# A change to a kernel

A Trainium2 kernel in Tile for eight cores. Each change is traced through the code before it is run; then its result is given, and at the end why.

## The inputs

From the reference program:

~~~python
kernel_name = 'mk_xattn_ffn_d1_seqx_r8_1c924b'
~~~

The reference program's inputs, by name, type and shape, before any split over the cores:

~~~text
x: bfloat16 [128, 64, 128]
ctx_1024: bfloat16 [128, 64, 128]
L0_xattn_Wq: bfloat16 [128, 8]
L0_xattn_bq: bfloat16 [8]
L0_xattn_Wout: bfloat16 [128, 128]
L0_xattn_bout: bfloat16 [128]
L0_ffn_ln1_g: bfloat16 [128]
L0_ffn_ln1_b: bfloat16 [128]
L0_ffn_Wqkv: bfloat16 [128, 384]
L0_ffn_bqkv: bfloat16 [384]
L0_ffn_Wo: bfloat16 [128, 128]
L0_ffn_bo: bfloat16 [128]
L0_ffn_ln2_g: bfloat16 [128]
L0_ffn_ln2_b: bfloat16 [128]
L0_ffn_gate_w: bfloat16 [128, 8]
L0_ffn_W1: bfloat16 [8, 128, 512]
L0_ffn_b1: bfloat16 [8, 512]
L0_ffn_W2: bfloat16 [8, 512, 128]
L0_ffn_b2: bfloat16 [8, 128]
L0_ffn_rW1: bfloat16 [128, 512]
L0_ffn_rb1: bfloat16 [512]
L0_ffn_rW2: bfloat16 [512, 128]
L0_ffn_rb2: bfloat16 [128]
L0_ffn_coef_w: bfloat16 [128, 2]
L0_ffn_coef_b: bfloat16 [2]
~~~

## The kernel

This version passes the check below. Parts that the changes do not touch are left out, as marked.

~~~python
import numpy as np
import concourse.bass as bass
import concourse.tile as tile
from concourse import mybir
from concourse.alu_op_type import AluOpType as OP
from concourse.libnrt import PhysicalAddress, get_dma_mask_from_physical, logical_to_physical_core_id
ACT = mybir.ActivationFunctionType
F32 = mybir.dt.float32
BF = mybir.dt.bfloat16
F16 = mybir.dt.float16
I32 = mybir.dt.int32
AX = mybir.AxisListType
ET = mybir.EngineType
SHARD = ("core_a", "core_b", "hbm")
SC = float(8 ** -0.5)
def input_shard_spec():
    return {"x": (SHARD, None, None), "ctx_1024": (SHARD, None, None)}
def _consts():
    ident = np.eye(128, dtype=np.float32)
    cst = np.zeros((128, 64), np.float32)
    for p in range(128):
        cst[p, (p % 32) // 8] = 1.0
# ... lines 23 to 25 left out
        cst[p, 16] = 8.0 - p
        cst[p, 17] = 1e-5
        cst[p, 18] = 1e-10
        cst[p, 20 + (p % 32) // 8] = SC
        cst[p, 19] = -1.0 if p == 127 else 0.0
        cst[p, 24] = 0.0 if p == 127 else 1.0
        cst[p, 25] = 1.0 if p == 127 else 0.0
        cst[p, 26:33] = 64.0 * np.arange(1, 8)
        cst[p, 33:41] = p + 128.0 * np.arange(8)
        cst[p, 41:49] = 448.0 - 64.0 * np.arange(8)
        cst[p, 49:56] = np.arange(7)
    sel = np.zeros((128, 960 + 256), np.float16)
    sel[:, 0:960] = np.arange(960)
    sel[:, 960:1088] = np.triu(np.ones((128, 128)), 1)
    sel[:, 1088:1216] = ident
    return ident, cst, sel
def kernel(tc, ins, outs):
    nc = tc.nc
    out = outs[0]
    ident_np, cst_np, sel_np = _consts()
    ident_d = nc.inline_tensor(ident_np, name="ident_c")
    cst_d = nc.inline_tensor(cst_np, name="cst_c")
    sel_d = nc.inline_tensor(sel_np, name="sel_c")
    P = 128
    V, S, G, TE = nc.vector, nc.scalar, nc.gpsimd, nc.tensor
    with (
        tc.sbuf_pool(name="w", bufs=1) as wp,
        tc.sbuf_pool(name="s", bufs=1) as sp,
        tc.sbuf_pool(name="r", bufs=2) as rp,
        tc.psum_pool(name="ps", bufs=8) as pp,
    ):
        def T(shape, dt, name, pool=sp, tag=None):
            return pool.tile(shape, dt, name=name, tag=tag or name)
        def PS(shape=None, dt=F32):
            return pp.tile(shape or [128, 512], dt, name="ps", tag="ps")
        def mm(o, l, r, start=True, stop=True):
            TE.matmul(o, lhsT=l, rhs=r, start=start, stop=stop, skip_group_check=True)
        xs = [T([P, 4, P], BF, "xs%d" % h) for h in range(2)]
        cs = [T([P, 4, P], BF, "cs%d" % h) for h in range(2)]
        xv = ins["x"][:].rearrange("b l d -> (b l) d").rearrange("(h p t) d -> h p (t d)", h=2, p=P)
        cv = ins["ctx_1024"][:].rearrange("b l d -> (b l) d").rearrange("(h p t) d -> h p (t d)", h=2, p=P)
        ident = T([P, P], F32, "ident", wp)
        cst = T([P, 64], F32, "cst", wp)
        wbuf = T([P, 248], BF, "wbuf", wp)
        nc.scalar.dma_start(out=cst[:], in_=cst_d[:])
        nc.scalar.dma_start(out=ident[:], in_=ident_d[:])
        S.preload_act_table_set("natural_log_exp_and_others")
        G.memset(wbuf[:], 0.0)
        G.dma_start(out=wbuf[:, 120:128], in_=ins["L0_xattn_Wq"][:])
        for h in range(2):
            nc.sync.dma_start(out=xs[h][:].rearrange("p t d -> p (t d)"), in_=xv[h])
        for h in range(2):
            nc.sync.dma_start(out=cs[h][:].rearrange("p t d -> p (t d)"), in_=cv[h])
        w1 = T([P, 8, 512], BF, "w1", tag="qm1")
        w1r = T([P, 512], BF, "w1r", wp)
        nc.sync.dma_start(out=w1[:], in_=ins["L0_ffn_W1"][:].rearrange("e d f -> d e f"))
        nc.sync.dma_start(out=w1r[:], in_=ins["L0_ffn_rW1"][:])
        identb = T([P, P], BF, "identb", wp)
        G.tensor_copy(identb[:], ident[:])
        rows = T([16, P], BF, "rows", wp)
        off = {}
        r = 0
        for nm, k in [("L0_ffn_ln1_g", 1), ("L0_ffn_ln1_b", 1), ("L0_ffn_bqkv", 3), ("L0_ffn_ln2_g", 1), ("L0_ffn_ln2_b", 1)]:
            off[nm] = r
            nc.sync.dma_start(out=rows[r:r + k, :], in_=ins[nm][:].rearrange("(k d) -> k d", d=P))
            r += k
        nrow = r
        row1 = lambda nm: ins[nm][:].rearrange("(o d) -> o d", o=1)
        r1 = T([1, 272], BF, "r1", wp)
        nc.sync.dma_start(out=r1[:, 0:128], in_=row1("L0_xattn_bout"))
        nc.sync.dma_start(out=r1[:, 128:256], in_=row1("L0_ffn_bo"))
        nc.sync.dma_start(out=r1[:, 256:264], in_=row1("L0_xattn_bq"))
        wout = T([P, P], BF, "wout", wp)
        nc.sync.dma_start(out=wout[:], in_=ins["L0_xattn_Wout"][:])
        wqkv = T([P, 384], BF, "wqkv", wp)
        nc.sync.dma_start(out=wqkv[:], in_=ins["L0_ffn_Wqkv"][:])
        wo = T([P, P], BF, "wo", wp)
        nc.sync.dma_start(out=wo[:], in_=ins["L0_ffn_Wo"][:])
        gw = T([P, 10], BF, "gw", wp)
        nc.sync.dma_start(out=gw[:, 0:8], in_=ins["L0_ffn_gate_w"][:])
        nc.sync.dma_start(out=gw[:, 8:10], in_=ins["L0_ffn_coef_w"][:])
        cbr = T([1, 2], BF, "cbr", wp)
        nc.sync.dma_start(out=cbr[:], in_=row1("L0_ffn_coef_b"))
        b1 = T([1, 9, 512], BF, "b1", wp)
        nc.sync.dma_start(out=b1[:, 0:8], in_=ins["L0_ffn_b1"][:].rearrange("(o e) f -> o e f", o=1))
        nc.sync.dma_start(out=b1[:, 8], in_=row1("L0_ffn_rb1"))
        b2 = T([9, P], BF, "b2", wp)
        nc.sync.dma_start(out=b2[0:8, :], in_=ins["L0_ffn_b2"][:])
        nc.sync.dma_start(out=b2[8:9, :], in_=row1("L0_ffn_rb2"))
        w2 = T([P, 8, 4, P], BF, "w2", wp)
        w2r = T([P, 4, P], BF, "w2r", wp)
        sel = T([P, 1216], F16, "sel", wp)
        iota, tri, idh = sel[:, 0:960], sel[:, 960:1088], sel[:, 1088:1216]
        nov = [T([P, 9], F32, "nov%d" % h) for h in range(2)]
        z2b = [T([P, 4, P], BF, "z2b%d" % h) for h in range(2)]
        for h in range(2):
            G.memset(nov[h][:], 0.0)
            G.memset(z2b[h][:], 1.0)
        e127 = T([1, P], BF, "e127", wp)
        G.memset(e127[:], 0.0)
        G.memset(e127[:, 127:128], 1.0)
        onesv = T([P, 9], F32, "onesv", wp)
        G.memset(onesv[:], 1.0)
        ones = T([P, P], BF, "ones", wp)
        G.memset(ones[:], 1.0)
        mneg = [T([P, 2, 4, 32], F32, "mneg%d" % i) for i in range(2)]
        for i in range(2):
            G.memset(mneg[i][:], 0.0)
        vaug = [T([P, 4, 16, 17], BF, "vaug%d" % h) for h in range(2)]
        for h in range(2):
            G.memset(vaug[h][:, :, :, 16:17], 1.0)
        def warm(n, o=None, src=None):
            o = PS()[:] if o is None else o
            src = cT[:, 0:512] if src is None else src
            for _ in range(n):
                mm(o, src[:, 0:128], src[:, 0:o.shape[-1]])
        def stats(src, st, mv, t):
            V.bn_stats(st[:, t], src)
            V.bn_aggr(mv[:, t], st[:, t])
        D = {}
        def rsqrt(var_ap, name, n, scale=1.0, bias=17):
            ln = T([P, n], F32, name + "ln")
            S.activation(ln[:], var_ap, ACT.Ln, bias=cst[:, bias:bias + 1], scale=scale)
            rs = T([P, n], F32, name + "rs")
            D["lastrs"] = S.activation(rs[:], ln[:], ACT.Exp, scale=-0.5).ins
            return rs
        with tc.manual_schedule(engines={ET.PE}):
# ... lines 153 to 159 left out
            def load_t(h):
                pt = PS([P, 4, P], BF)
                for k in range(4):
                    TE.transpose(pt[:, k], cs[h][:, k], identb[:])
                S.copy(cT[:, 512 * h:512 * h + 512].rearrange("p (q t) -> p t q", t=4), pt[:])
            for h in range(2):
                for k in range(4):
                    stats(xs[h][:, k], st0, mv0, 4 * h + k)
                rs0 = rsqrt(mv0[:, 4 * h:4 * h + 4, 1], "a%d" % h, 4)
                for k in range(4):
                    t = 4 * h + k
                    (G if k == 3 else V).tensor_scalar(z0[:, t], xs[h][:, k], mv0[:, t, 0:1], rs0[:, k:k + 1], OP.subtract, OP.mult)
            xflat = xs[0][:].rearrange("p t d -> p (t d)")
            load_t(0)
# ... lines 174 to 178 left out
            for h in range(2):
                pt = PS([P, 4, P], BF)
                for k in range(4):
                    TE.transpose(pt[:, k], z0[:, 4 * h + k], identb[:])
                zv = zT[:, 512 * h:512 * h + 512].rearrange("p (q t) -> p t q", t=4)
                S.copy(zv[:, 0:2], pt[:, 0:2])
                V.tensor_copy(zv[:, 2:4], pt[:, 2:4])
                warm(1, src=xflat)
                for b in range(8 * h, 8 * h + 8):
                    mm(qps[:, 0:64], wbuf[:, 120 - 8 * b:248 - 8 * b], zT[:, 64 * b:64 * b + 64], b == 0, b == 15)
            kext = T([P, 3, 64], BF, "kext")
            qext = T([P, 2, 64], BF, "qext")
            V.tensor_copy(kext[:], kps[:, 0:64].unsqueeze(1).to_broadcast([P, 3, 64]))
            V.tensor_copy(qext[:], qps[:, 0:64].unsqueeze(1).to_broadcast([P, 2, 64]))
            kx = kext[:].rearrange("p a b -> p (a b)")
            qx = qext[:].rearrange("p a b -> p (a b)")
# ... lines 195 to 198 left out
            mine = T([P, 64], F32, "mine")
            V.tensor_scalar(mine[:], crp[:, 0:64], 1.0 / 1024, None, OP.mult)
            every = T([P, 8, 64], F32, "every")
            with tc.collective(replica_groups=[list(range(8))], shared_outs=[every[:]], sems=1) as cc:
                (recv,) = cc.sems
                inc = cc.remote_dma_broadcast_einops(every[:], mine[:], remote_sem=recv, repeat="R p f -> S p R f")
                cc.wait_inc(recv, inc, acquire=[every[:]])
            G.tensor_copy(w2[0:1, 0, 0, 0:1], every[0:1, 0, 0:1])
            G.tensor_copy(w2r[0:1, 0, 0:1], every[0:1, 0, 0:1])
            G.tensor_copy(sel[0:1, 0:1], every[0:1, 0, 0:1])
            nc.sync.dma_start(out=sel[:], in_=sel_d[:])
            nc.sync.dma_start(out=w2[:].rearrange("p e c d -> p e (c d)"), in_=ins["L0_ffn_W2"][:].rearrange("e (p c) d -> p e (c d)", c=4))
            nc.sync.dma_start(out=w2r[:].rearrange("p c d -> p (c d)"), in_=ins["L0_ffn_rW2"][:].rearrange("(p c) d -> p (c d)", c=4))
# ... lines 212 to 228 left out
            def col(nm, k=0):
                return cols[:, off[nm] + k:off[nm] + k + 1]
# ... lines 231 to 235 left out
            w1p = T([P, 9, 4, P], BF, "w1p", wp)
            def foldw(e0, e1, after=None):
                for e in range(e0, e1):
                    ps = PS()
                    mm(ps[:], fold[:], w1[:, e] if e < 8 else w1r[:], True, False)
                    mm(ps[:], e127[:], b1[:, e], False, True)
                    dst, src = w1p[:, e].rearrange("p c q -> p q c"), ps[:].rearrange("p (q c) -> p q c", c=4)
                    if after is None:
                        S.copy(dst, src)
                    else:
                        with tc.issue_after(after):
                            S.copy(dst, src)
# ... lines 248 to 304 left out
            def yadd(h):
                if h == 1:
                    with tc.issue_after(D["z1i"]):
                        return yadd_(h)
                return yadd_(h)
# ... lines 310 to 329 left out
            def xnt(h):
                ps = PS()
                for k in range(4):
                    TE.transpose(ps[:, 128 * k:128 * k + 128], D["z1", h][:, k], ident[:])
                S.activation(xnT[h][:].rearrange("p (b t i) -> p t b i", t=4, i=16), ps[:].rearrange("p (t b i) -> p t b i", t=4, i=16), ACT.Identity, bias=col("L0_ffn_ln1_b"), scale=col("L0_ffn_ln1_g"))
# ... lines 335 to 355 left out
            def vproj(h):
                ps = PS()
                for k in range(4):
                    mm(ps[:, 128 * k:128 * k + 128], xnT[h][:, 128 * k:128 * k + 128], wqkvf[:, 256:384])
                src = ps[:].rearrange("p (g d) -> p g d", d=8)
                va = vaug[h][:].rearrange("p t h e -> p (t h) e")
                S.copy(va[:, :, 0:8], src)
                V.tensor_sub(va[:, :, 8:16], src, va[:, :, 0:8])
            def s1(u):
                h = u // 2
                banks = [PS() for _ in range(4)]
                for t2 in range(2):
                    for bb in range(2):
                        for i in range(4):
                            rs = slice(32 * i, 32 * i + 32)
                            c0 = ((2 * u + t2) % 4) * 128 + bb * 64
                            mm(banks[i][64 * bb:64 * bb + 64, 256 * t2:256 * t2 + 256].rearrange("p (r k) -> p r k", r=4), qT[h][rs, c0:c0 + 64], km[h][rs, :, c0:c0 + 64])
                mn = mneg[u % 2]
                for i in range(4):
                    V.tensor_reduce(mn[:, :, i, 0:4], banks[i][:].rearrange("p (t r k) -> p t r k", t=2, r=4), AX.X, OP.max)
            def s2m(u):
                h = u // 2
                banks = [PS() for _ in range(4)]
                for t2 in range(2):
                    for bb in range(2):
                        for i in range(4):
                            rs = slice(32 * i, 32 * i + 32)
                            c0 = ((2 * u + t2) % 4) * 128 + bb * 64
                            mm(banks[i][64 * bb:64 * bb + 64, 256 * t2:256 * t2 + 256].rearrange("p (r k) -> p r k", r=4), kT[h][rs, c0:c0 + 64], qm[h][rs, :, c0:c0 + 64], t2 == 0, False)
                D["s2", u] = banks
            def mt(u):
                mn = mneg[u % 2]
                ps = PS()
                mtm = rp.tile([P, 2, 4, 128], BF, name="mtm")
                warm(1, ps[:, 256:512])
                for t2 in range(2):
                    TE.transpose(ps[:, 128 * t2:128 * t2 + 128], mn[:, t2].rearrange("p a b -> p (a b)"), ident[:])
                mtc = rp.tile([P, 256], BF, name="mtc")
                S.copy(mtc[:], ps[:, 0:256])
                for r in range(4):
                    V.tensor_scalar(mtm[:, :, r], mtc[:].rearrange("p (t q) -> p t q", t=2), cst[:, 4 + r:5 + r], None, OP.mult)
                D["mtm", u] = mtm
            def mtmm(u):
                banks = D["s2", u]
                mtm = D["mtm", u]
                for t2 in range(2):
                    for bb in range(2):
                        for i in range(4):
                            rs = slice(32 * i, 32 * i + 32)
                            mm(banks[i][64 * bb:64 * bb + 64, 256 * t2:256 * t2 + 256].rearrange("p (r k) -> p r k", r=4), ones[rs, 0:64], mtm[rs, t2, :, 64 * bb:64 * bb + 64], False, True)
                pT = rp.tile([P, 4, 2, 4, 64], F16, name="pT")
                for i in range(4):
                    S.activation(pT[:, i], banks[i][:].rearrange("p (t r k) -> p t r k", t=2, r=4), ACT.Exp)
                D["pT", u] = pT
            def pv(u):
                h = u // 2
                pT = D["pT", u]
                os_ = [PS(), PS()]
                for t2 in range(2):
                    warm(2 if u < 2 else 1, os_[t2][:, 272:512])
                for i in range(4):
                    for t2 in range(2):
                        t = (2 * u + t2) % 4
                        for hd in range(4 * i, 4 * i + 4):
                            for bb in range(2):
                                bs = slice(64 * bb, 64 * bb + 64)
                                mm(os_[t2][bs, 17 * hd:17 * hd + 17], pT[bs, i, t2, hd % 4, :], vaug[h][bs, t, hd, :], hd == 0, hd == 15)
                for t2 in range(2):
                    t = (2 * u + t2) % 4
                    ov = os_[t2][:, 0:272].rearrange("p (h e) -> p h e", e=17)
                    rd = rp.tile([P, 16], F32, name="rd")
                    cu = rp.tile([P, 16, 8], F32, name="cu")
                    cv_ = ctx[h][:, t].rearrange("p (h d) -> p h d", d=8)
                    if u == 3:
                        V.reciprocal(rd[:], ov[:, :, 16])
                        V.tensor_reduce(cu[:], ov[:, :, 0:16].rearrange("p h (two d) -> p h d two", two=2), AX.X, OP.add)
                        D["nrm"] = V.tensor_mul(cv_, cu[:], rd[:].unsqueeze(2).to_broadcast([P, 16, 8])).ins
                    else:
                        oc = rp.tile([P, 16, 17], F32, name="oc")
                        S.copy(oc[:], ov)
                        V.reciprocal(rd[:], oc[:, :, 16])
                        G.tensor_add(cu[:], oc[:, :, 0:8], oc[:, :, 8:16])
                        G.tensor_tensor(cv_, cu[:], rd[:].unsqueeze(2).to_broadcast([P, 16, 8]), op=OP.mult)
            def ctxt(h):
                ps = PS()
                for k in range(4):
                    TE.transpose(ps[:, 128 * k:128 * k + 128], ctx[h][:, k], ident[:])
                cT2 = T([P, 512], F32, "ctxT%d" % h)
                S.copy(cT2[:].rearrange("p (t b i) -> p b t i", t=4, i=16), ps[:].rearrange("p (b t i) -> p b t i", t=4, i=16))
                D["ctxT", h] = cT2
            def wo_ln(h):
                ps = PS()
                for k in range(4):
                    mm(ps[:, 128 * k:128 * k + 128], D["ctxT", h][:, 128 * k:128 * k + 128], wof[:])
                x2 = T([P, 4, P], F32, "x2%d" % h)
                V.tensor_add(x2[:], ps[:].rearrange("p (k d) -> p k d", d=P), xlb[h][:])
                st = T([P, 4, 6], F32, "st2%d" % h)
                mv = T([P, 4, 2], F32, "mv2%d" % h)
                for k in range(4):
                    stats(x2[:, k], st, mv, k)
                rs3 = rsqrt(mv[:, :, 1], "d%d" % h, 4)
                z2 = T([P, 4, P], F32, "z2%d" % h, tag="z1%d" % h)
                nb = T([P, 4], F32, "nb%d" % h)
                V.scalar_tensor_tensor(nb[:], mv[:, :, 0], -1.0, rs3[:], OP.mult, OP.mult)
                for k in range(4):
                    if k < 2:
                        V.tensor_scalar(z2[:, k], x2[:, k], mv[:, k, 0:1], rs3[:, k:k + 1], OP.subtract, OP.mult)
                    else:
                        S.activation(z2[:, k], x2[:, k], ACT.Identity, bias=nb[:, k:k + 1], scale=rs3[:, k:k + 1])
                acc = T([P, 4, P], F32, "acc%d" % h)
                G.tensor_copy(z2b[h][:, :, 0:127], z2[:, :, 0:127])
                G.tensor_add(acc[:], x1[h][:], x2[:])
                D["z2", h] = z2
                D["acc", h] = acc
            def z2t(h):
                ps = PS()
                for k in range(4):
                    TE.transpose(ps[:, 128 * k:128 * k + 128], D["z2", h][:, k], ident[:])
                xt = T([P, 512], F32, "xt%d" % h, tag="xnT%d" % h)
                S.activation(xt[:], ps[:], ACT.Identity, bias=col("L0_ffn_ln2_b"), scale=col("L0_ffn_ln2_g"))
                xtb = T([P, 512], BF, "xtb%d" % h)
                S.activation(xtb[:], ps[:], ACT.Identity, bias=cst[:, 25:26], scale=cst[:, 24:25])
                D["xt", h] = xt
                D["xtb", h] = xtb
            def gate(h):
                ps = PS()
                mm(ps[:, 0:40], onesf[:], cb40[:].rearrange("p t e -> p (t e)"), True, False)
                for k in range(4):
                    mm(ps[:, 10 * k:10 * k + 10], D["xt", h][:, 128 * k:128 * k + 128], gwf[:], False, True)
                lv = ps[:, 0:40].rearrange("p (t e) -> p t e", e=10)
                gm = T([P, 4, 2], F32, "gm%d" % h)
                V.tensor_reduce(gm[:, :, 0], lv[:, :, 0:8], AX.X, OP.max)
                oh = T([P, 4, 8], F32, "oh%d" % h)
                V.tensor_tensor(oh[:], lv[:, :, 0:8], gm[:, :, 0:1].to_broadcast([P, 4, 8]), op=OP.is_equal)
                cv8 = cst[:, 8:16].unsqueeze(1).to_broadcast([P, 4, 8])
                V.tensor_mul(oh[:], oh[:], cv8)
                code = T([P, 4], BF, "code%d" % h)
                V.tensor_reduce(code[:], oh[:], AX.X, OP.max)
                ohh = T([P, 4, 8], F16, "ohh%d" % h)
                V.tensor_tensor(ohh[:], cv8, code[:].unsqueeze(2).to_broadcast([P, 4, 8]), op=OP.is_equal)
                D["ohh", h] = ohh
                e64 = T([P, 4], F32, "e64%d" % h)
                G.tensor_scalar(e64[:], code[:], -64.0, 512.0, OP.mult, OP.add)
                D["e64", h] = e64
                V.tensor_reduce(gm[:, :, 1], lv[:, :, 8:10], AX.X, OP.max)
                lg = T([P, 4, 10], F32, "lg%d" % h)
                V.tensor_sub(lg[:, :, 0:8], lv[:, :, 0:8], gm[:, :, 0:1].to_broadcast([P, 4, 8]))
                V.tensor_sub(lg[:, :, 8:10], lv[:, :, 8:10], gm[:, :, 1:2].to_broadcast([P, 4, 2]))
                D["code", h] = code
                eg = T([P, 4, 10], F32, "eg%d" % h)
                D["eg", h] = S.activation(eg[:], lg[:], ACT.Exp).ins
                D["eg_", h] = eg
            def gate_b(h):
                eg = D["eg_", h]
                gs = T([P, 4, 2], F32, "gs%d" % h)
                V.tensor_reduce(gs[:, :, 0], eg[:, :, 0:8], AX.X, OP.add)
                V.tensor_reduce(gs[:, :, 1], eg[:, :, 8:10], AX.X, OP.add)
                gr = T([P, 4, 2], F32, "gr%d" % h)
                V.reciprocal(gr[:], gs[:])
                cf = T([P, 4, 2], F32, "cf%d" % h)
                V.tensor_mul(cf[:], eg[:, :, 8:10], gr[:, :, 1:2].to_broadcast([P, 4, 2]))
                a0 = T([P, 4, 1], F32, "a0%d" % h)
                V.tensor_mul(a0[:], cf[:, :, 0:1], gr[:, :, 0:1])
                oha = T([P, 4, 9], F32, "oha%d" % h)
                V.tensor_mul(oha[:, :, 0:8], D["ohh", h][:], a0[:].to_broadcast([P, 4, 8]))
                D["a0", h] = a0
                V.tensor_copy(oha[:, :, 8], cf[:, :, 1])
                D["oha", h] = oha
            def ranks(h):
                oh = D["ohh", h]
                of = oh[:].rearrange("p t e -> p (t e)")
                ps = PS()
                mm(ps[:, 0:32], tri, of, True, False)
                for k in range(4):
                    mm(ps[:, 32:40], ones[:], oh[:, k], False, k == 3)
                for d in range(1, 4):
                    mm(ps[:, 8 * d:32], ones[:], of[:, 0:32 - 8 * d], False, d == 3)
                r32 = T([P, 4, 8], F32, "r32%d" % h)
                V.tensor_mul(r32[:], ps[:, 0:32].rearrange("p (t e) -> p t e", e=8), oh[:])
                r4 = T([P, 4], F32, "r4%d" % h)
                V.tensor_reduce(r4[:], r32[:], AX.X, OP.add)
                cmp = T([P, 8, 7], F32, "cmp%d" % h)
                V.tensor_tensor(cmp[:], ps[:, 32:40].unsqueeze(2).to_broadcast([P, 8, 7]), cst[:, 26:33].unsqueeze(1).to_broadcast([P, 8, 7]), op=OP.is_gt)
                V.tensor_reduce(nov[h][:, 1:9], cmp[:], AX.X, OP.add)
                inc = T([P, 9], F32, "inc%d" % h)
                V.tensor_tensor_scan(inc[:], onesv[:], nov[h][:], 0.0, OP.mult, OP.add)
                dl = T([P, 8], F32, "dl%d" % h)
                V.scalar_tensor_tensor(dl[:], inc[:, 0:8], 64.0, cst[:, 41:49], OP.mult, OP.add)
                dm = T([P, 4, 8], F32, "dm%d" % h)
                V.tensor_mul(dm[:], dl[:].unsqueeze(1).to_broadcast([P, 4, 8]), oh[:])
                d4 = T([P, 4], F32, "d4%d" % h)
                V.tensor_reduce(d4[:], dm[:], AX.X, OP.add)
                sl = T([P, 4], F32, "sl%d" % h)
                V.scalar_tensor_tensor(sl[:], r4[:], 64.0, d4[:], OP.is_ge, OP.mult)
                V.tensor_add(r4[:], r4[:], D["e64", h][:])
                V.tensor_add(sl[:], sl[:], r4[:])
                slh = T([P, 4], F16, "slh%d" % h)
                V.tensor_copy(slh[:], sl[:])
                D["sl", h], D["slh", h] = sl, slh
                pm = T([P, 4, 960], F16, "pm%d" % h)
                for a, b in ((0, 512), (512, 960)):
                    for k in range(4):
                        V.tensor_scalar(pm[:, k, a:b], iota[:, a:b], sl[:, k:k + 1], None, OP.is_equal)
                D["pm", h] = pm
                cj = T([1, 7, 8], F32, "cj%d" % h)
                V.tensor_tensor(cj[:], inc[0:1, 1:9].unsqueeze(1).to_broadcast([1, 7, 8]), cst[0:1, 49:56].unsqueeze(2).to_broadcast([1, 7, 8]), op=OP.is_le)
                ej = T([1, 7], F32, "ej%d" % h)
                V.tensor_reduce(ej[:], cj[:], AX.X, OP.add)
                ei = T([1, 7], I32, "ei%d" % h)
                V.tensor_scalar(ei[:], ej[:], 7.0, None, OP.min)
                D["ei", h] = ei
            def slotrows(h):
                ps = PS()
                for k in range(4):
                    mm(ps[:, 128 * k:128 * k + 128], D["slh", h][:, k:k + 1].to_broadcast([P, P]), idh)
                bc = T([P, 512], F16, "bc%d" % h)
                S.copy(bc[:], ps[:])
                pt = T([P, 8, 512], F16, "pt%d" % h, tag="km%d" % h)
                for q in range(8):
                    V.tensor_scalar(pt[:, q], bc[:], cst[:, 33 + q:34 + q], None, OP.is_equal)
                D["pt", h] = pt
            def dispatch(h, part):
                a, b = ((0, 512), (512, 960))[part]
                if part == 0:
                    D["xsb", h] = T([P, 960], BF, "xsb%d" % h)
                ps = PS()
                for k in range(4):
                    mm(ps[:, 0:b - a], z2b[h][:, k], D["pm", h][:, k, a:b], k == 0, k == 3)
                V.tensor_copy(D["xsb", h][:, a:b], ps[:, 0:b - a])
            def ohat(h):
                ps = PS()
                for k in range(4):
                    TE.transpose(ps[0:9, 128 * k:128 * k + 128], D["oha", h][:, k], ident[:])
                oT = T([9, 512], BF, "ohaT%d" % h)
                V.tensor_copy(oT[:], ps[0:9, :])
                D["ohaT", h] = oT
            def regs(h):
                _, v = nc.values_load_multi_w_load_instructions(D["ei", h][:], engines=[ET.PE], min_val=0, max_val=7, skip_runtime_bounds_check_because="a count of eight comparisons, clamped to 7")
                D["v", h] = v
            def w1mm(h, part, defer=False):
                xsb, n = D["xsb", h], (8, 7)[part]
                if part == 0:
                    D["hbt", h] = T([P, 2, 4, 512], BF, "hb%d" % h, tag="qm%d" % h)
                D["hb", h, part] = D["hbt", h][:, part]
                for c in range(4):
                    ps = PS()
                    for e in range(n):
                        w = w1p[:, e, c] if part == 0 else w1p[:, bass.ds(D["v", h][e], 1), c, :].rearrange("p o f -> p (o f)")
                        cols_ = slice(512 * part + 64 * e, 512 * part + 64 * e + 64)
                        mm(ps[:, 64 * e:64 * e + 64], w, xsb[:, cols_], e == 0, e == n - 1)
                    if defer:
                        D["w1p", h, part, c] = ps
                    else:
                        gelu(h, part, c, ps)
            def gelu(h, part, c, ps):
                n = (8, 7)[part]
                with tc.issue_after(D["eg", 1]):
                    S.activation(D["hb", h, part][:, c, 0:64 * n], ps[:, 0:64 * n], ACT.Gelu)
            def w2mm(h):
                ys = [PS(), PS(), PS()]
                y = T([P, 8, P], BF, "y%d" % h, tag="kT%d" % h)
                D["y", h] = y
                def blk(part, e):
                    p0 = 0 if part else 64 * (e % 2)
                    o = ys[part * (1 + e % 2)][p0:p0 + 64, 128 * (e // 2):128 * (e // 2) + 128]
                    for c in range(4):
                        w = w2[:, e, c] if part == 0 else w2[:, bass.ds(D["v", h][e], 1), c, :].rearrange("p o f -> p (o f)")
                        mm(o, D["hb", h, part][:, c, 64 * e:64 * e + 64], w, e < 2 and c == 0, c == 3)
                for e in range(8):
                    blk(0, e)
                    if e < 7:
                        blk(1, e)
                S.copy(y[:, 0:4], ys[0][:].rearrange("p (q d) -> p q d", d=P))
                S.copy(y[0:64, 4:8], ys[1][0:64, :].rearrange("p (q d) -> p q d", d=P))
                V.tensor_copy(y[64:128, 4:7], ys[2][0:64, 0:384].rearrange("p (q d) -> p q d", d=P))
            def combine(h, k):
                if k == 0:
                    D["io", h] = PS()
                ps = D["io", h][:, 128 * k:128 * k + 128]
                for q in range(8):
                    m = 64 if q == 7 else 128
                    mm(ps, D["pt", h][0:m, q, 128 * k:128 * k + 128], D["y", h][0:m, q], k == 0 and q == 0, q == 7)
                if k % 2 == 0:
                    D["res", h, k // 2] = T([P, 2, P], BF, "res%d%d" % (h, k // 2))
                V.scalar_tensor_tensor(D["res", h, k // 2][:, k % 2], ps, D["a0", h][:, k], D["acc", h][:, k], OP.mult, OP.add)
            def rm1(h):
                hr = T([P, 4, 512], BF, "hr%d" % h, tag="vrep")
                with tc.issue_after(D["eg", 1]):
                    for c in range(4):
                        ps = PS()
                        mm(ps[:], w1p[:, 8, c], D["xtb", h][:])
                        S.activation(hr[:, c], ps[:], ACT.Gelu)
                D["hr", h] = hr
            def bias2(h):
                ps = PS()
                for k in range(4):
                    mm(ps[:, 128 * k:128 * k + 128], D["ohaT", h][:, 128 * k:128 * k + 128], b2[:])
                acc = D["acc", h]
                V.tensor_add(acc[:], ps[:].rearrange("p (k d) -> p k d", d=P), acc[:])
            def rm2(h):
                ps = PS()
                acc = D["acc", h]
                for k in range(4):
                    for c in range(4):
                        mm(ps[:, 128 * k:128 * k + 128], D["hr", h][:, c, 128 * k:128 * k + 128], w2r[:, c], c == 0, c == 3)
                for k in range(4):
                    V.scalar_tensor_tensor(acc[:, k], ps[:, 128 * k:128 * k + 128], D["oha", h][:, k, 8:9], acc[:, k], OP.mult, OP.add)
            alls = [T([P, 7, 256], BF, "alls%d" % i) for i in range(4)]
            def clear_alls():
                with tc.issue_after(D["xl", 1]):
                    for t in alls:
                        G.memset(t[:], 0.0)
            def send(cc, h, g):
                res, land, sem = D["res", h, g], alls[2 * h + g], cc.sems[2 * h + g]
                for arm in tc.SwitchCoreId([ET.Pool]):
                    base = arm.logical - arm.logical % 8
                    rank = arm.logical % 8
                    phys = [logical_to_physical_core_id(base + r, arm.node_id_4) for r in range(8)]
                    if rank == 0:
                        if h == 0 and g == 0:
                            cc.wait_entry_barrier(synchronizes=[t[:] for t in alls])
                        n = sum(bin(get_dma_mask_from_physical(phys[r], phys[0])).count("1") for r in range(1, 8))
                        cc.wait_inc(sem, n, acquire=[land[:]])
                    else:
                        pa = PhysicalAddress.from_phys(phys[0], node_id=arm.node_id_4)
                        cc.remote_dma(land[:, rank - 1], res[:].rearrange("p t d -> p (t d)"), remote_sem=sem, pid=pa.pnc, routing_id=pa.rid, dma_engine_mask=get_dma_mask_from_physical(phys[rank], phys[0]))
                dst = out[:].rearrange("b l d -> (b l) d").rearrange("(r h p g t) d -> h g p r (t d)", r=8, h=2, p=P, g=2)
                nc.scalar.dma_start(out=dst[h, g][:, 0], in_=res[:].rearrange("p t d -> p (t d)"))
                nc.sync.dma_start(out=dst[h, g][:, 1:8], in_=land[:])
            mps = PS()
            for h in range(2):
                hs = slice(64 * h, 64 * h + 64)
                TE.matmul(mps[hs, 0:128], lhsT=wn[hs, :], rhs=woutf[hs, :], start=True, stop=True)
            M = T([P, P], F32, "M")
            V.tensor_copy(M[:], mps[:, 0:128])
# ... lines 691 to 722 left out
            mt(3)
            warm(1)
            z2t(0)
            warm(3)
            mtmm(3)
            gate(0)
            warm(1)
            pv(3)
            warm(2)
            ctxt(1)
            ranks(0)
            wo_ln(1)
            dispatch(0, 0)
            w1mm(0, 0, True)
            dispatch(0, 1)
            slotrows(0)
            gate_b(0)
            z2t(1)
            gate(1)
            for c in range(4):
                gelu(0, 0, c, D["w1p", 0, 0, c])
            regs(0)
            w1mm(0, 1)
            ranks(1)
            rm1(0)
            dispatch(1, 0)
            dispatch(1, 1)
            gate_b(1)
            slotrows(1)
            w1mm(1, 0)
            regs(1)
            ohat(0)
            bias2(0)
            w2mm(0)
            w1mm(1, 1)
            rm2(0)
            ohat(1)
            bias2(1)
            with tc.collective(replica_groups=[list(range(8))], shared_outs=[t[:] for t in alls], sems=4) as cc:
                for k in range(4):
                    combine(0, k)
                    if k % 2:
                        send(cc, 0, k // 2)
                rm1(1)
                w2mm(1)
                rm2(1)
                for k in range(4):
                    combine(1, k)
                    if k % 2:
                        send(cc, 1, k // 2)
~~~

## The check

Each version is built for the chip and then run in the instruction-level simulator with its race detector on. The run must end, and the outputs must be finite and agree with the reference within bounds. A version can fail by a data race, a semaphore race, a deadlock, NaN or inf, wrong values, a read of memory that it has not written, or a refusal by the build. The simulator fills memory that was never written with NaN and refuses most reads of bytes that still belong to an earlier tile. Tile gives a tile its slot at its first write; tiles of one tag take their slots in the order in which the code first writes them, while other ready work may be reordered; a deadlock over slots is found when the kernel is built. The race detector takes semaphore waits and drains, with what follows from them, as order. Queue order serves between TensorE's matmuls and transposes, except in the row-tile case below; on another engine it does not order a compute instruction's write after an earlier compute instruction's read, whatever the distance. It also counts as data races, when nothing orders them, two engines on one PSUM bank and 32-partition quadrant, reads included; two matmuls from different row tiles of one tiling mode into one bank and quadrant; and two Pool instructions in which different Q7 cores both read or both write the same 16 partitions, the cores being counted from each operand's start partition. A wait on an engine's compute instruction covers its earlier compute instructions. Most reads of SBUF or PSUM bytes last written under another tensor's name are refused, padding included.

## Change 1, to the kernel above

~~~diff
--- before.py
+++ after.py
@@ -109,23 +109,21 @@
         b1 = T([1, 9, 512], BF, "b1", wp)
         nc.sync.dma_start(out=b1[:, 0:8], in_=ins["L0_ffn_b1"][:].rearrange("(o e) f -> o e f", o=1))
         nc.sync.dma_start(out=b1[:, 8], in_=row1("L0_ffn_rb1"))
-        b2 = T([9, P], BF, "b2", wp)
-        nc.sync.dma_start(out=b2[0:8, :], in_=ins["L0_ffn_b2"][:])
-        nc.sync.dma_start(out=b2[8:9, :], in_=row1("L0_ffn_rb2"))
+        b2 = T([8, P], BF, "b2", wp)
+        nc.sync.dma_start(out=b2[:], in_=ins["L0_ffn_b2"][:])
+        rb2 = T([1, 4, P], BF, "rb2", wp)
+        for k in range(4):
+            nc.sync.dma_start(out=rb2[:, k], in_=row1("L0_ffn_rb2"))
         w2 = T([P, 8, 4, P], BF, "w2", wp)
         w2r = T([P, 4, P], BF, "w2r", wp)
         sel = T([P, 1216], F16, "sel", wp)
         iota, tri, idh = sel[:, 0:960], sel[:, 960:1088], sel[:, 1088:1216]
         nov = [T([P, 9], F32, "nov%d" % h) for h in range(2)]
         z2b = [T([P, 4, P], BF, "z2b%d" % h) for h in range(2)]
-        for h in range(2):
-            G.memset(nov[h][:], 0.0)
-            G.memset(z2b[h][:], 1.0)
         e127 = T([1, P], BF, "e127", wp)
         G.memset(e127[:], 0.0)
         G.memset(e127[:, 127:128], 1.0)
         onesv = T([P, 9], F32, "onesv", wp)
-        G.memset(onesv[:], 1.0)
         ones = T([P, P], BF, "ones", wp)
         G.memset(ones[:], 1.0)
         mneg = [T([P, 2, 4, 32], F32, "mneg%d" % i) for i in range(2)]
@@ -453,7 +451,8 @@
                 mv = T([P, 4, 2], F32, "mv2%d" % h)
                 for k in range(4):
                     stats(x2[:, k], st, mv, k)
-                rs3 = rsqrt(mv[:, :, 1], "d%d" % h, 4)
+                rs3 = T([P, 4], F32, "rs3%d" % h)
+                G.tensor_scalar(rs3[:], mv[:, :, 1], 1e-5, -0.5, OP.add, OP.pow)
                 z2 = T([P, 4, P], F32, "z2%d" % h, tag="z1%d" % h)
                 nb = T([P, 4], F32, "nb%d" % h)
                 V.scalar_tensor_tensor(nb[:], mv[:, :, 0], -1.0, rs3[:], OP.mult, OP.mult)
@@ -503,7 +502,16 @@
                 V.tensor_sub(lg[:, :, 8:10], lv[:, :, 8:10], gm[:, :, 1:2].to_broadcast([P, 4, 2]))
                 D["code", h] = code
                 eg = T([P, 4, 10], F32, "eg%d" % h)
-                D["eg", h] = S.activation(eg[:], lg[:], ACT.Exp).ins
+                if h == 0:
+                    D["eg", h] = S.activation(eg[:], lg[:], ACT.Exp).ins
+                else:
+                    th = T([P, 4, 10], F32, "th")
+                    with tc.issue_after(D["eg", 0]):
+                        S.activation(th[:], lg[:], ACT.Tanh, scale=0.5)
+                    dn = T([P, 4, 10], F32, "dn")
+                    V.tensor_scalar(dn[:], th[:], -1.0, 1.0, OP.mult, OP.add)
+                    V.reciprocal(dn[:], dn[:])
+                    V.scalar_tensor_tensor(eg[:], th[:], 1.0, dn[:], OP.add, OP.mult)
                 D["eg_", h] = eg
             def gate_b(h):
                 eg = D["eg_", h]
@@ -516,11 +524,8 @@
                 V.tensor_mul(cf[:], eg[:, :, 8:10], gr[:, :, 1:2].to_broadcast([P, 4, 2]))
                 a0 = T([P, 4, 1], F32, "a0%d" % h)
                 V.tensor_mul(a0[:], cf[:, :, 0:1], gr[:, :, 0:1])
-                oha = T([P, 4, 9], F32, "oha%d" % h)
-                V.tensor_mul(oha[:, :, 0:8], D["ohh", h][:], a0[:].to_broadcast([P, 4, 8]))
                 D["a0", h] = a0
-                V.tensor_copy(oha[:, :, 8], cf[:, :, 1])
-                D["oha", h] = oha
+                D["cf", h] = cf
             def ranks(h):
                 oh = D["ohh", h]
                 of = oh[:].rearrange("p t e -> p (t e)")
@@ -551,12 +556,16 @@
                 V.tensor_add(sl[:], sl[:], r4[:])
                 slh = T([P, 4], F16, "slh%d" % h)
                 V.tensor_copy(slh[:], sl[:])
-                D["sl", h], D["slh", h] = sl, slh
+                D["sl", h], D["slh", h], D["inc", h] = sl, slh, inc
+            def perm(h):
+                sl = D["sl", h]
                 pm = T([P, 4, 960], F16, "pm%d" % h)
                 for a, b in ((0, 512), (512, 960)):
                     for k in range(4):
                         V.tensor_scalar(pm[:, k, a:b], iota[:, a:b], sl[:, k:k + 1], None, OP.is_equal)
                 D["pm", h] = pm
+            def blocks(h):
+                inc = D["inc", h]
                 cj = T([1, 7, 8], F32, "cj%d" % h)
                 V.tensor_tensor(cj[:], inc[0:1, 1:9].unsqueeze(1).to_broadcast([1, 7, 8]), cst[0:1, 49:56].unsqueeze(2).to_broadcast([1, 7, 8]), op=OP.is_le)
                 ej = T([1, 7], F32, "ej%d" % h)
@@ -581,14 +590,14 @@
                 ps = PS()
                 for k in range(4):
                     mm(ps[:, 0:b - a], z2b[h][:, k], D["pm", h][:, k, a:b], k == 0, k == 3)
-                V.tensor_copy(D["xsb", h][:, a:b], ps[:, 0:b - a])
+                S.copy(D["xsb", h][:, a:b], ps[:, 0:b - a])
             def ohat(h):
                 ps = PS()
                 for k in range(4):
-                    TE.transpose(ps[0:9, 128 * k:128 * k + 128], D["oha", h][:, k], ident[:])
-                oT = T([9, 512], BF, "ohaT%d" % h)
-                V.tensor_copy(oT[:], ps[0:9, :])
-                D["ohaT", h] = oT
+                    mm(ps[0:8, 128 * k:128 * k + 128], D["ohh", h][:, k], idh)
+                oT = T([8, 512], BF, "ohT%d" % h)
+                S.copy(oT[:], ps[0:8, :])
+                D["ohT", h] = oT
             def regs(h):
                 _, v = nc.values_load_multi_w_load_instructions(D["ei", h][:], engines=[ET.PE], min_val=0, max_val=7, skip_runtime_bounds_check_because="a count of eight comparisons, clamped to 7")
                 D["v", h] = v
@@ -609,7 +618,7 @@
                         gelu(h, part, c, ps)
             def gelu(h, part, c, ps):
                 n = (8, 7)[part]
-                with tc.issue_after(D["eg", 1]):
+                with tc.issue_after(D["eg", 0]):
                     S.activation(D["hb", h, part][:, c, 0:64 * n], ps[:, 0:64 * n], ACT.Gelu)
             def w2mm(h):
                 ys = [PS(), PS(), PS()]
@@ -628,41 +637,45 @@
                 S.copy(y[:, 0:4], ys[0][:].rearrange("p (q d) -> p q d", d=P))
                 S.copy(y[0:64, 4:8], ys[1][0:64, :].rearrange("p (q d) -> p q d", d=P))
                 V.tensor_copy(y[64:128, 4:7], ys[2][0:64, 0:384].rearrange("p (q d) -> p q d", d=P))
-            def combine(h, k):
-                if k == 0:
-                    D["io", h] = PS()
-                ps = D["io", h][:, 128 * k:128 * k + 128]
-                for q in range(8):
-                    m = 64 if q == 7 else 128
-                    mm(ps, D["pt", h][0:m, q, 128 * k:128 * k + 128], D["y", h][0:m, q], k == 0 and q == 0, q == 7)
-                if k % 2 == 0:
-                    D["res", h, k // 2] = T([P, 2, P], BF, "res%d%d" % (h, k // 2))
-                V.scalar_tensor_tensor(D["res", h, k // 2][:, k % 2], ps, D["a0", h][:, k], D["acc", h][:, k], OP.mult, OP.add)
+            def combine(h, g):
+                bank = PS()
+                for t in range(2):
+                    k = 2 * g + t
+                    ps = bank[:, 128 * t:128 * t + 128]
+                    ks = slice(128 * k, 128 * k + 128)
+                    mm(ps, D["ohT", h][:, ks], b2[:], t == 0, False)
+                    for q in range(8):
+                        m = 64 if q == 7 else 128
+                        mm(ps, D["pt", h][0:m, q, ks], D["y", h][0:m, q], False, q == 7)
+                res = T([P, 2, P], BF, "res%d%d" % (h, g))
+                D["res", h, g] = res
+                for t in range(2):
+                    k = 2 * g + t
+                    V.scalar_tensor_tensor(res[:, t], bank[:, 128 * t:128 * t + 128], D["a0", h][:, k], D["acc", h][:, k], OP.mult, OP.add)
             def rm1(h):
                 hr = T([P, 4, 512], BF, "hr%d" % h, tag="vrep")
-                with tc.issue_after(D["eg", 1]):
-                    for c in range(4):
-                        ps = PS()
-                        mm(ps[:], w1p[:, 8, c], D["xtb", h][:])
+                for c in range(4):
+                    ps = PS()
+                    mm(ps[:], w1p[:, 8, c], D["xtb", h][:])
+                    with tc.issue_after(D["eg", 0]):
                         S.activation(hr[:, c], ps[:], ACT.Gelu)
                 D["hr", h] = hr
-            def bias2(h):
-                ps = PS()
-                for k in range(4):
-                    mm(ps[:, 128 * k:128 * k + 128], D["ohaT", h][:, 128 * k:128 * k + 128], b2[:])
+            def rm2(h):
+                ps = PS()
                 acc = D["acc", h]
-                V.tensor_add(acc[:], ps[:].rearrange("p (k d) -> p k d", d=P), acc[:])
-            def rm2(h):
-                ps = PS()
-                acc = D["acc", h]
+                mm(ps[:], ones[0:1, :], rb2[:].rearrange("o k d -> o (k d)"), True, False)
                 for k in range(4):
                     for c in range(4):
-                        mm(ps[:, 128 * k:128 * k + 128], D["hr", h][:, c, 128 * k:128 * k + 128], w2r[:, c], c == 0, c == 3)
-                for k in range(4):
-                    V.scalar_tensor_tensor(acc[:, k], ps[:, 128 * k:128 * k + 128], D["oha", h][:, k, 8:9], acc[:, k], OP.mult, OP.add)
+                        mm(ps[:, 128 * k:128 * k + 128], D["hr", h][:, c, 128 * k:128 * k + 128], w2r[:, c], False, c == 3)
+                for k in range(4):
+                    V.scalar_tensor_tensor(acc[:, k], ps[:, 128 * k:128 * k + 128], D["cf", h][:, k, 1:2], acc[:, k], OP.mult, OP.add)
             alls = [T([P, 7, 256], BF, "alls%d" % i) for i in range(4)]
             def clear_alls():
                 with tc.issue_after(D["xl", 1]):
+                    G.memset(onesv[:], 1.0)
+                    for h in range(2):
+                        G.memset(nov[h][:], 0.0)
+                        G.memset(z2b[h][:], 1.0)
                     for t in alls:
                         G.memset(t[:], 0.0)
             def send(cc, h, g):
@@ -729,44 +742,43 @@
             warm(1)
             pv(3)
             warm(2)
+            ranks(0)
             ctxt(1)
-            ranks(0)
+            blocks(0)
+            rm1(0)
             wo_ln(1)
+            perm(0)
             dispatch(0, 0)
-            w1mm(0, 0, True)
             dispatch(0, 1)
             slotrows(0)
             gate_b(0)
+            ohat(0)
+            w1mm(0, 0)
             z2t(1)
-            gate(1)
-            for c in range(4):
-                gelu(0, 0, c, D["w1p", 0, 0, c])
             regs(0)
             w1mm(0, 1)
+            gate(1)
             ranks(1)
-            rm1(0)
+            perm(1)
+            rm2(0)
+            w2mm(0)
+            blocks(1)
             dispatch(1, 0)
             dispatch(1, 1)
+            slotrows(1)
+            ohat(1)
             gate_b(1)
-            slotrows(1)
             w1mm(1, 0)
             regs(1)
-            ohat(0)
-            bias2(0)
-            w2mm(0)
-            w1mm(1, 1)
-            rm2(0)
-            ohat(1)
-            bias2(1)
             with tc.collective(replica_groups=[list(range(8))], shared_outs=[t[:] for t in alls], sems=4) as cc:
-                for k in range(4):
-                    combine(0, k)
-                    if k % 2:
-                        send(cc, 0, k // 2)
+                combine(0, 0)
+                send(cc, 0, 0)
+                combine(0, 1)
+                send(cc, 0, 1)
+                w1mm(1, 1)
                 rm1(1)
                 w2mm(1)
                 rm2(1)
-                for k in range(4):
-                    combine(1, k)
-                    if k % 2:
-                        send(cc, 1, k // 2)
+                for g in range(2):
+                    combine(1, g)
+                    send(cc, 1, g)
~~~

### Trace

1. Hunks in diff order.
 - `b2` becomes [8, P]. A new `rb2` [1, 4, P] BF is loaded by four DMAs.
 - The Pool memsets of `nov`, `z2b` and `onesv` leave the start and go into `clear_alls`.
 - `wo_ln`: `rsqrt` is replaced by a Pool `tensor_scalar` with add and pow into `rs3`.
 - `gate(1)`: Exp becomes Tanh plus three Vector ops, with new tiles `th` and `dn`. `D["eg", 1]` is no longer set.
 - `gate_b`: `oha` is dropped and `D["cf", h]` added.
 - `ranks` is split into `ranks`, `perm` and `blocks`.
 - `dispatch` evacuates on Scalar. `ohat` transposes `ohh` by a matmul with `idh`.
 - `gelu` and `rm1` issue after `D["eg", 0]`.
 - `combine` takes a pair g and one bank, with the expert bias inside. `bias2` goes. `rm2` takes `rb2` through a ones row.
 - The tail is reordered, and `w1mm(1, 1)` moves into the collective.

2. Bias loads. `b2[:]` is [8, 128] and was `b2[0:8, :]`, so the source shape fits. Each `rb2[:, k]` is [1, 128] from `row1("L0_ffn_rb2")`, [1, 128]. For k = 0 to 3 the four writes cover elements 0 to 511, so all of `rb2[:].rearrange("o k d -> o (k d)")` is written before the matmul.

3. Moved memsets. Who writes `nov[h][:, 0]`, `onesv` and `z2b[h][:, :, 127]` before their first read? Only `clear_alls` does now. The printed tail has no call of it, so the call stands in the left-out lines before `mt(3)`. `ranks(0)`, `ranks(1)`, `wo_ln(1)` and both dispatches are printed later, so for these the memset precedes in program order, and Tile keeps write-before-read and write-before-write on the same tile.

 `wo_ln(0)` is also called in the left-out lines, before `z2t(0)`. If `clear_alls` came after it, `G.memset(z2b[h][:], 1.0)` would overwrite `z2b[0][:, :, 0:127]`. That relative order is not printed and is not guessed. The block hangs on `D["xl", 1]`; its setter is not printed either, though `xlb` is an input that `wo_ln` needs. No printed line shows a fault.

4. The Pool `rs3`. `G.tensor_scalar(rs3[:], mv[:, :, 1], 1e-5, -0.5, OP.add, OP.pow)` has SBUF operands starting at partition 0, [P, 4] in and out, with fp32 immediates. GpSimd may read and write SBUF, and no PSUM is named. The value is (var + 1e-5)^-0.5, which equals exp(-0.5 ln(var + 1e-5)) with the old bias column 17. Whether Pool accepts pow the Trainium skill does not say; that is unknown behaviour of the builder. `nb` and `z2` read `rs3` on Vector and Scalar, under its own name, and Tile adds the waits. Each core k works on partitions 16k to 16k+15, as in the neighbouring Pool copies, so no two cores share partitions.

5. Tanh form. With t = tanh(x/2), exp(x) = (1 + t)/(1 - t). `dn` is -t + 1, then its reciprocal; `eg` is (t + 1) * `dn`. `lg` is at most 0 because the maximum is subtracted, so t is in (-1, 0] and `dn` starts in [1, 2], never zero. At x = 0 the result is 1. For very negative x, 1 + t loses relative accuracy, but its absolute error stays near 1e-7, beside a sum of at least 1. No NaN arises. In-place `V.reciprocal(dn[:], dn[:])` is elementwise on the same addresses and is fp32.

 Does any printed line still read `D["eg", 1]`? `gelu` and `rm1` both now name `D["eg", 0]`, set by `gate(0)`, which is printed before `rm1(0)`. `gate_b` reads `D["eg_", h]`, which both arms set. This closes.

6. Split `ranks`. `blocks` reads `D["inc", h]`, `perm` reads `D["sl", h]`; both are set at the end of `ranks`. Tail order: ranks(0), blocks(0), perm(0), dispatch(0, *), then regs(0); and ranks(1), perm(1), blocks(1), dispatch(1, *), regs(1). `ei` is therefore written before either load, and `pm` before either dispatch. `slh`, used by `slotrows`, is set in `ranks`.

7. `ohat`. For each k, lhsT is `ohh[:, k]`, [128, 8] F16, and rhs is `idh`, [128, 128] F16: the output is 8 x 128 at `ps[0:8, 128k:128k+128]`. All four use start, which clears the bank's bits and not its data, and no later matmul accumulates there. All 512 columns of rows 0 to 7 are written; `S.copy(oT[:], ps[0:8, :])` reads exactly those. One-hot values are exact in BF.

8. `combine(h, g)`. At t = 0, `mm(ps, ohT[:, ks], b2[:], True, False)` has K = 8, M = 128 and N = 128, and clears the bits of the bank in all four quadrants. The eight q matmuls add to columns 0 to 127. At t = 1 the first has start False on columns 128 to 255, whose bits are clear, so it overwrites; q = 0 to 7 add. Row positions: K = 8, K = 128 and K = 64 (q = 7) all start at partition 0, so no two row tiles of one mode meet.

 The Vector reads come after all 18 matmuls in program order, and Tile serialises two engines on one bank, so no collision arises with t = 1's writes.

 Values: (sum + b2[e]) * a0 + acc, where formerly `oha` carried oh * a0 into `bias2`. These are the same sums. Columns: k = 2g + t, giving 0 and 1, then 2 and 3; `res` is [P, 2, P] as `send` expects.

9. `rm2`. `mm(ps[:], ones[0:1, :], rb2..., True, False)` has K = 1 and N = 512, one bank exactly, and fills it with rb2 four times. The 16 following matmuls have start False and accumulate. K = 1 and K = 128 again both begin at row 0. `acc += ps * cf[:, k, 1:2]` gives cf1 * (hr W2 + rb2). The old `oha` column 8 held cf1 for both weight and bias. `cf` is a [P, 4, 2] tile, so the slice is [P, 1]. `gate_b(0)` precedes `rm2(0)`, and `gate_b(1)` precedes `rm2(1)`.

10. Slots. Does the new PE order make a cycle over the eight banks?
 - `rm1(0)`: four banks, each released by a Gelu that needs `D["eg", 0]`, which depends on `gate(0)`, already earlier on PE. `hr0` needs the old `vrep` tile's readers; these are in left-out lines, before `mt(3)`.
 - `w1mm(0, 0)`: each bank goes at once to `gelu`; the four banks formerly held by deferral are now free sooner.
 - `gate(1)` is released by Vector ops on its own logits.
 - `w2mm(0)` needs three banks, with Gelu results from `w1mm(0, 1)`, earlier.
 - `hr1` shares tag `vrep` with `hr0`; `rm2(0)` comes before `rm1(1)`, so the slot is free.
 - `hb1` uses `qm1` and `y1` uses `kT1`; their attention readers are earlier than `pv(3)`.
 - `xt1` takes `xnT1`, read by `vproj(1)`. `pt0` and `pt1` take `km` slots last read in `s1`.
 Every release depends only on earlier PE work. No cycle appears.

11. Collective. `send` is unchanged: four semaphores, indexed 2h + g from 0 to 3, one per landing tile. Rank 0's Pool waits for seven senders. Work placed after `send(cc, 0, 1)`, namely w1mm(1, 1), rm1(1), w2mm(1), rm2(1), uses PE, Scalar and Vector and no Pool op, so a blocked Pool holds up nothing the senders need. The senders wait for rank 0 only through the entry barrier, whose `alls` memsets still sit in `clear_alls`. `D["v", 1]` comes from `regs(1)` before the block, and `w2mm(0)` with `D["v", 0]` stands before it too.

12. `dispatch` on Scalar writes `xsb` in BF from PSUM, legal for that engine. `w1mm` reads columns 0 to 511, then 512 to 959, both copied. Space growth is `rb2` 1024 bytes plus small tiles against the removed `oha` and rsqrt tiles; the total cannot be formed from the printed lines.

13. Forecast. No printed line yields a race, a cycle, an unwritten read or a changed value. The riskiest new access is the `z2b` memset in `clear_alls` against `wo_ln(0)`, closed for h = 1 by the printed tail and unprinted for h = 0; next is pow on Pool. The version is expected to pass.

Verdict before the run: it passes the check (chance of passing: 71 in 100).

### Result

The version was refused by the build.

~~~text
AssertionError: tensor_scalar on nc.gpsimd: op0=add and op1=pow must each be one of bypass, add, subtract, mult, max, min, is_equal, is_gt, is_ge, is_le, is_lt, the Pool engine's TENSOR_SCALAR op set (neuron-cc: NCC_IXCG966 "Instruction engine check failed (Pool)"; a bit-vector op pair is a Vector-engine-only form there, NCC_IBIR766). not_equal and the bit-vector ops run on nc.vector.tensor_scalar; divide, pow, mod and abs_max on neither engine's tensor_scalar
~~~

## Trying a fix

The message names one call, `tensor_scalar` on `nc.gpsimd` with op0=add and op1=pow. Add is in its permitted list and pow is not; it also says that pow runs on neither engine's `tensor_scalar`. The line is the change's `G.tensor_scalar(rs3[:], mv[:, :, 1], 1e-5, -0.5, OP.add, OP.pow)` in `wo_ln`. Moving it to Vector would therefore fail too. Step 4 had left this open. A repair has to supply (var + 1e-5)^-0.5 as [P, 4] fp32 from permitted operations. The kernel's `rsqrt` does so with Ln, whose bias is column 17, and Exp with scale -0.5. It holds for any variance, where a Newton iteration needs a bounded start. The other printed Pool `tensor_scalar` calls use subtract with mult and mult with add, all permitted.

~~~diff
--- before.py
+++ after.py
@@ -452,6 +452,5 @@
                 for k in range(4):
                     stats(x2[:, k], st, mv, k)
-                rs3 = T([P, 4], F32, "rs3%d" % h)
-                G.tensor_scalar(rs3[:], mv[:, :, 1], 1e-5, -0.5, OP.add, OP.pow)
+                rs3 = rsqrt(mv[:, :, 1], "d%d" % h, 4)
                 z2 = T([P, 4, P], F32, "z2%d" % h, tag="z1%d" % h)
                 nb = T([P, 4], F32, "nb%d" % h)
~~~

No printed call uses pow any longer, and `rsqrt` built and ran in the version that passed. Its Ln and Exp for h = 1 may now fall between Gelus, which costs table loads but not values. It needs one more [P, 4] tile per half than `rs3`. The refusal came before the run, so it may hide a second fault: the moved `z2b` memset against `wo_ln(0)` in left-out lines, a space total, or a semaphore order in the new tail. Chance of passing: 68 in 100.

The patched version passed the check.

The run confirms that the refused `OP.pow` form was the whole obstacle for this check; the patched version was not run on a chip. The patch cures the fault for the check. It gives up one part of the change: `wo_ln` again takes its power by Ln and Exp on Scalar. The printed code shows no other place to mend. The call of `clear_alls` is in left-out lines; the pass shows only that its memsets spoiled no value that the check compares.

## Why change 1 failed

The build holds each op of a Pool `tensor_scalar` to a fixed set, so one op outside it refuses the whole instruction, however legal its memory and shapes are. The rule comes from the message. Before the change these lines were protected because `rsqrt` took the power as two Scalar activations, which that set does not govern.

On a chip. The build refuses this version, so no program exists and nothing reaches a chip.

The trace in hindsight. Step 4 went wrong. It reached the exact line and checked memory, shapes and value, but called Pool's acceptance of pow "unknown behaviour of the builder" and went on. The line held the only printed `OP.pow`: the other printed Pool `tensor_scalar` calls use `OP.subtract, OP.mult` and `OP.mult, OP.add`, and `rsqrt` takes this power by `ACT.Ln` and `ACT.Exp`. That would have marked the line as the main risk, though not proved the refusal. Step 13 ranked it second, behind the `z2b` memset, and forecast a pass. The patched version keeps that memset where the change put it, and it passed.

Step 11 says "Rank 0's Pool waits for seven senders" and "a blocked Pool holds up nothing the senders need". Pool does not wait there: `cc.wait_inc(sem, n, acquire=[land[:]])` only declares the count and holds no engine; this core's later accesses of `land` wait. The step's conclusion stands.

To carry over. When a change moves arithmetic to a Pool `tensor_scalar`, check each of its two ops against the set that instruction accepts there; `pow` is refused in it, and on Vector's `tensor_scalar` as well.
